# A change to a kernel

A Trainium2 kernel in raw Bass. Each change is traced through the code before it is run; then its result is given, and at the end why.

## The inputs

From the reference program:

~~~python
kernel_name = 'mk_adaln_ffn_d2_seqx_r4_cb9d26'
~~~

The reference program's inputs, by name, type and shape:

~~~text
x: float32 [4, 512, 256]
cond_8: float32 [4, 8]
L0_cond_weight: float32 [8, 256, 256]
L0_cond_mask: float32 [256, 256]
L0_cond_bias: float32 [256]
L0_ffn_router_w: float32 [8, 256]
L0_ffn_expert_weights: float32 [8, 256, 256]
L1_cond_W_base: float32 [256, 256]
L1_cond_b_base: float32 [256]
L1_cond_As: float32 [8, 16, 256]
L1_cond_Bs: float32 [8, 256, 16]
L1_ffn_gate_w: float32 [256, 8]
L1_ffn_exp_gate: float32 [8, 256, 352]
L1_ffn_exp_up: float32 [8, 256, 352]
L1_ffn_exp_down: float32 [8, 352, 256]
L1_ffn_sh_gate: float32 [2, 256, 352]
L1_ffn_sh_up: float32 [2, 256, 352]
L1_ffn_sh_down: float32 [2, 352, 256]
~~~

## The kernel

This version passes the check below. Parts that the changes do not touch are left out, as marked.

~~~python
from contextlib import ExitStack
import concourse.bass as bass
from concourse import mybir
ALU = mybir.AluOpType
ACT = mybir.ActivationFunctionType
AX = mybir.AxisListType
F32 = mybir.dt.float32
F16 = mybir.dt.float16
I32 = mybir.dt.int32
P = 128
HI, LO = 0, 1
PASSES = ((HI, HI), (LO, HI), (HI, LO))
SWB = 64.0
SH0 = SWB
SX = 8.0
SW = 64.0
SWC = 32.0
SH1 = SX * SWC
SA = 512.0
LORA_SCALE = 2.0
EPS_TOPK = 1e-6
FAR = 1e30
def build_program(nc, cond_row, cond_er, xT, x, wc, mask, bias0, router, w0, wbase, bias1, lora_a, lora_b,
                  gate, w1, out):
    _, KT, N = xT.shape
    D = KT * P
    B = cond_er.shape[1]
    G = wc.shape[1]
    E = gate.shape[2]
    S = N // B
    NT = N // P
    TPB = S // P
    PAIRS = E // 2
    PW = 2 * D
    NEXP, WE = w1.shape[1:]
    FT = 3
    F = (WE - FT * D) // (2 * KT)
    FS = [min(P, F - P * f) for f in range(FT)]
    SHARED = NEXP - E
    FLAT = NEXP * WE
    NP = NT
    PIECE = FLAT // NP
    K_TOP = 2
    TILES = (N * K_TOP + E * (P - 1)) // P
    PAD = E // 2
    LOOPS = (TILES - 5) // 2
    TWO = NT // 2
    UN = SHARED * B
    EARLY = B + 1
    YR = 8
    w1_flat = w1.rearrange("p e w -> p (e w)")
    slot_rows = nc.dram_tensor("slot_rows", (TILES * P, 2 * D), F16).ap()
    slot_out = nc.dram_tensor("slot_out", (TILES * P, D), F32).ap()
    with ExitStack() as ctx:
        def sb(name, shape, dt, where=ctx):
            return where.enter_context(nc.sbuf_tensor(name, shape, dt))
        def sem(name):
            return ctx.enter_context(nc.semaphore(name))
        def flat(ap):
            return ap.rearrange("p a b -> p (a b)")
        xs = sb("xs", [P, NT, 2, KT, P], F16)
        hs = sb("hs", [P, 2, KT, N], F16)
        x1 = sb("x1", [P, NT, D], F32)
        w1s = sb("w1s", [P, 2, FLAT], F16)
# ... lines 65 to 67 left out
        ycol = sb("ycol", [P, B * G], F32)
# ... lines 69 to 72 left out
        ident16 = sb("ident16", [P, P], F16)
        before = sb("before", [P, P], F16)
        ones16 = sb("ones16", [P, P], F16)
        zrow = sb("zrow", [P, 2 * D], F16)
        rank_e = sb("rank_e", [P, E], F32)
        tile_no = sb("tile_no", [1, TILES, E], F32)
        t1 = sb("t1", [P, NT, E], F32)
# ... lines 80 to 90 left out
        base = sb("base", [P, E], F32)
        idx = sb("idx", [P, 2, NT], I32)
        tef = sb("tef", [1, TILES], F32)
        te = sb("te", [1, TILES], I32)
        te4 = sb("te4", [1, LOOPS, 4], I32)
        exp_warm = sb("exp_warm", [1, 1], F32)
        l0 = ExitStack()
        w0s = sb("w0s", [P, 2, KT, E * D], F16, l0)
        first = ExitStack()
        wbs = sb("wbs", [P, B, 2, KT, D], F16, first)
        mask_in = sb("mask_in", [P, KT * D], F32, first)
        wacc = sb("wacc", [P, B, KT * D], F32, first)
        first.close()
        second = ExitStack()
# ... lines 105 to 112 left out
        sil = sb("sil", [P, 2, S], F32)
        prod = sb("prod", [P, 2, S], F32)
        acts = sb("acts", [P, 2, FT, 2, S], F16)
        rows = sb("rows", [P, 2, 2 * D], F16)
        rT = sb("rT", [P, 2, 2, KT, P], F16)
        ract = sb("ract", [P, 2, 2, F], F16)
        aT = sb("aT", [P, 2, FT, 2, P], F16)
        yb = sb("yb", [P, 2, D], F32)
        yg = sb("yg", [P, YR, K_TOP, D], F32)
        wc_in = x1[:].rearrange("p a b -> p (a b)").rearrange("p (g w) -> p g w", g=G)
        w0_in = [w1s[:, hl, FLAT - (n + 1) * 2 * KT * PW:FLAT - n * 2 * KT * PW].bitcast(F32)
                 .rearrange("p (k w) -> p k w", k=KT) for hl in range(2) for n in range(2)]
# ... lines 125 to 127 left out
        diag = w1s[:, HI, diag_at:diag_at + 2 * 2 * G * P].bitcast(F32).rearrange("p (b g m) -> p b g m", b=2, g=G)
        bank = [ctx.enter_context(nc.psum_tensor(f"bank{i}", [P, 512], F32)) for i in range(8)]
        bank16 = [b[:].bitcast(F16) for b in bank]
# ... lines 131 to 135 left out
        sm = {n: sem(n) for n in names}
        s_wc = [sem(f"s_wc{c}") for c in range(4)]
        s_xin = [sem(f"s_xin{c}") for c in range(B)]
        s_w0in = [sem(f"s_w0in{c}") for c in range(PAIRS)]
        s_piece = [sem(f"s_piece{c}") for c in range(NP)]
        s_row = [sem(f"s_row{c}") for c in range(2)]
        s_yst = [sem(f"s_yst{c}") for c in range(2)]
        s_yg = [sem(f"s_yg{c}") for c in range(YR)]
        SMALL = 16 * 5
        block = ctx.enter_context(nc.Block())
        def w_gu(hl, e, k, g, f):
            o = e * WE + k * 2 * F + g * F + f * P
            return w1s[:, hl, o:o + FS[f]]
# ... lines 149 to 155 left out
        def turned():
            return bank[6][:, 0:2 * D].rearrange("p (t k n) -> p t k n", t=2, k=KT)
        def known(i):
            return not isinstance(i, int) or 0 <= i < TILES
        def again(i):
            return not isinstance(i, int) or i >= 2
        def landed(i, par):
            return i * 8 + (16 - 8 * par)
        def run_tiles(eng, step, ahead):
            for s in range(-2, 3):
                step(s, s % 2)
            pairs = (TILES - 3 - ahead) // 2
            with eng.Fori(0, pairs) as j:
                step(j * 2 + 3, 1)
                step(j * 2 + 4, 0)
            for s in range(3 + 2 * pairs, TILES + 1):
                step(s, s % 2)
        @block.sync
        def _(sp):
# ... lines 175 to 183 left out
            for c in range(B):
                sp.dma_start(x_in[c], xT[:, :, c * S:(c + 1) * S]).then_inc(s_xin[c], 16)
                sp.dma_start(w0_in[c], w0[:, :, c * PW:(c + 1) * PW]).then_inc(s_w0in[c], 16)
            sp.wait_ge(sm["s_wacc"], 2)
            sp.wait_ge(sm["s_wbp"], 1)
            sp.dma_start(x1[:], x).then_inc(sm["s_xm"], 16)
            sp.wait_ge(sm["s_hlo"], B * KT)
            sp.wait_ge(sm["s_xlo"], B)
            sp.dma_start(la[:], lora_a).then_inc(sm["s_lw"], 16)
            sp.dma_start(lb[:], lora_b).then_inc(sm["s_lw"], 16)
            sp.dma_start(wb_in[:], wbase).then_inc(sm["s_lw"], 16)
            for i in range(NP):
# ... lines 196 to 198 left out
                if i == 3:
                    sp.wait_ge(sm["s_const"], 1)
                    sp.dma_start(slot_rows.rearrange("(i p) w -> p i w", p=P),
                                 zrow[:].unsqueeze(1).to_broadcast([P, TILES, 2 * D])).then_inc(sm["s_zero"], 16)
            def load(i, par):
                sp.dma_start(rows[:, par], slot_rows[bass.ds(i * P, P), :]).then_inc(s_row[par], 16)
            def step(s, par):
                if known(s + 4):
                    sp.wait_ge(sm["s_ra"], s + 3)
                    load(s + 4, par)
                if known(s - 1):
                    sp.wait_ge(sm["s_ry"], s)
                    sp.dma_start(slot_out[bass.ds((s - 1) * P, P), :], yb[:, 1 - par]).then_inc(s_yst[1 - par], 16)
            sp.wait_ge(sm["s_scat"], 16 * K_TOP * NT)
            load(0, 0)
            load(1, 1)
            run_tiles(sp, step, 4)
            for t in range(0, NT, 2):
                sp.wait_ge(sm["s_acc"], (UN - B) * TPB + t + 2)
                sp.wait_ge(sm["s_cmb"], (t + 2) * K_TOP)
                sp.dma_start(out[:, t:t + 2], x1[:, t:t + 2]).then_inc(sm["s_out"], 16)
            sp.wait_ge(sm["s_out"], 16 * TWO)
        @block.gpsimd
        def _(pool):
            done = [0]
            def link(ins):
                done[0] += 1
                ins.then_inc(sm["s_pool"], 1)
                pool.wait_ge(sm["s_pool"], done[0])
            link(nc.gpsimd.memset(ident[:], 0.0))
            link(nc.gpsimd.affine_select(out=ident[:], in_=ident[:], compare_op=ALU.not_equal, fill=1.0, base=0,
                                         pattern=[[-1, P]], channel_multiplier=1))
            nc.gpsimd.memset(zrow[:], 0.0)
            nc.gpsimd.iota(rank_e[:], [[-1, E]], base=E, channel_multiplier=0, allow_small_or_imprecise_dtypes=True)
            nc.gpsimd.iota(tile_no[:], [[1, TILES], [0, E]], base=0, channel_multiplier=0,
                           allow_small_or_imprecise_dtypes=True)
# ... lines 235 to 251 left out
            for i in range(NP):
                pool.wait_ge(sm["s_pcsc"], i + 1)
                nc.gpsimd.tensor_tensor(w1s[:, LO, i * PIECE:(i + 1) * PIECE], piece[:, i % 2],
                                        w1s[:, HI, i * PIECE:(i + 1) * PIECE], ALU.subtract).then_inc(sm["s_pclo"], 1)
            pool.wait_ge(sm["s_zero"], 16)
            pool.wait_ge(sm["s_idx"], 1)
            pool.wait_ge(sm["s_rows"], NT)
            for t in range(NT):
                for k in range(K_TOP):
                    pool.indirect_dma_start(slot_rows, bass.IndirectOffsetOnAxis(idx[:, k, t:t + 1], 0),
                                            xs[:, t].rearrange("p a k n -> p (a k n)"), None).then_inc(sm["s_scat"], 16)
            pool.wait_ge(s_yst[0], 16 * ((TILES + 1) // 2))
            pool.wait_ge(s_yst[1], 16 * (TILES // 2))
            for t in range(NT):
                if t >= YR:
                    pool.wait_ge(sm["s_cmb"], (t - YR + 1) * K_TOP)
                for k in range(K_TOP):
                    pool.indirect_dma_start(yg[:, t % YR, k], None, slot_out,
                                            bass.IndirectOffsetOnAxis(idx[:, k, t:t + 1], 0)).then_inc(s_yg[t % YR], 16)
        @block.scalar
        def _(act):
            def h_hi(layer, c):
                for o in range(KT):
                    i = layer * B * KT + c * KT + o
                    act.wait_ge(sm["s_h"], i + 1)
                    nc.scalar.activation(hs[:, HI, o, c * S:(c + 1) * S], bank[4 + i % 2][:], ACT.Identity,
                                         bias=b_sc[:, layer, o:o + 1]).then_inc(sm["s_hhi"], 1)
            def x_hi(c):
                act.wait_ge(s_xin[c], 16)
                nc.scalar.activation(chunk(c, HI), x_in[c].rearrange("p k (t n) -> p k t n", n=P),
                                     ACT.Copy).then_inc(sm["s_xhi"], 1)
            def wb_hi(b):
                act.wait_ge(sm["s_wacc"], b + 1)
                nc.scalar.activation(flat(wbs[:, b, HI]), wacc[:, b], ACT.Copy).then_inc(sm["s_wbhi"], 1)
            def w0_hi(j):
                act.wait_ge(s_w0in[j], 16)
                nc.scalar.activation(w0s[:, HI, :, j * PW:(j + 1) * PW], w0_in[j], ACT.Copy,
                                     scale=SW).then_inc(sm["s_w0hi"], 1)
                act.wait_ge(sm["s_w0hi"], j + 1)
                nc.scalar.activation(w0_in[j], w0_in[j], ACT.Copy, scale=SW).then_inc(sm["s_w0sc"], 1)
# ... lines 292 to 297 left out
            act.wait_ge(sm["s_small"], SMALL)
            nc.scalar.activation(rs[:, :, HI], rin[:], ACT.Copy, scale=SW).then_inc(sm["s_rsp"], 1)
            x_hi(0)
            x_hi(1)
            wb_hi(0)
            wb_hi(1)
            x_hi(2)
            wb_hi(2)
            h_hi(0, 0)
            wb_hi(3)
            x_hi(3)
            h_hi(0, 1)
            w0_hi(0)
            h_hi(0, 2)
            w0_hi(1)
            h_hi(0, 3)
            nc.scalar.activation(exp_warm[:], ident[0:1, 0:1], ACT.Exp)
            def exps(n, tiles, scale):
                act.wait_ge(sm["s_exq"], n + 1)
                nc.scalar.activation(ex[:, tiles], ex[:, tiles], ACT.Exp, scale=scale).then_inc(sm["s_exp"], 1)
            exps(0, slice(0, NT // 2), 1.0 / (SH0 * SW))
            w0_hi(2)
            w0_hi(3)
            act.wait_ge(sm["s_xm"], 16)
            act.wait_ge(sm["s_r0"], 1)
            def add_bias(t):
                nc.scalar.activation(x1[:, t], x1[:, t], ACT.Identity, bias=BIAS[:, t:t + 1]).then_inc(sm["s_bias"], 1)
            def tr_hi(m):
                act.wait_ge(sm["s_tr"], m + 1)
                nc.scalar.activation(xs[:, 2 * m:2 * m + 2, HI], turned(), ACT.Copy, scale=SX).then_inc(sm["s_trhi"], 1)
            def copy_rows(c, tiles=(0, TPB - 1)):
                for t in range(c * TPB + tiles[0], c * TPB + tiles[1] + 1):
                    act.wait_ge(sm["s_rt"], t + 1)
                    nc.scalar.activation(xs[:, t].rearrange("p a k n -> p (a k n)"), bank16[4 + t % 2][:, 0:2 * D],
                                         ACT.Copy).then_inc(sm["s_rows"], 1)
            def split_piece(i):
                act.wait_ge(s_piece[i], 16)
# ... lines 335 to 361 left out
            def shared_act(i):
                u, f = i // FT, i % FT
                M = FS[f]
# ... lines 365 to 387 left out
            def step(s, par):
                i, q = s + 1, 1 - par
                if known(i):
                    act.wait_ge(sm["s_rg"], i + 1)
                    if again(i):
                        act.wait_ge(sm["s_rprod"], i - 1)
                    nc.scalar.activation(sil[:, q, 0:F], bank[2 * q][:, 0:F], ACT.Silu,
                                         scale=1.0 / (SH1 * SW)).then_inc(sm["s_rsil"], 1)
                    act.wait_ge(sm["s_rprod"], i + 1)
                    if again(i):
                        act.wait_ge(sm["s_rc"], i - 1)
                    nc.scalar.activation(ract[:, q, HI], prod[:, q, 0:F], ACT.Copy).then_inc(sm["s_rhi"], 1)
                i = s - 1
                if known(i):
                    act.wait_ge(sm["s_rd"], i + 1)
                    if again(i):
                        act.wait_ge(s_yst[q], landed(i - 2, q))
                    nc.scalar.activation(yb[:, q], bank[6 + q][:, 0:D], ACT.Copy).then_inc(sm["s_ry"], 1)
            act.wait_ge(sm["s_prod"], EARLY * FT)
            run_tiles(act, step, 1)
            act.wait_ge(sm["s_rprod"], TILES)
            for i in range(EARLY * FT, UN * FT):
                shared_act(i)
        @block.vector
        def _(dve):
            done = [0]
            def link(ins):
                done[0] += 1
                ins.then_inc(sm["s_dve"], 1)
                dve.wait_ge(sm["s_dve"], done[0])
            def h_lo(layer, c):
                for o in range(KT):
                    i = layer * B * KT + c * KT + o
                    dve.wait_ge(sm["s_hhi"], i + 1)
                    nc.vector.scalar_tensor_tensor(hs[:, LO, o, c * S:(c + 1) * S], bank[4 + i % 2][:],
                                                   b_sc[:, layer, o:o + 1], hs[:, HI, o, c * S:(c + 1) * S],
                                                   ALU.add, ALU.subtract).then_inc(sm["s_hlo"], 1)
            def masked(b):
                src = wacc[:, b] if b < 2 else bank[4 + b][:]
                if b == 2:
                    dve.wait_ge(sm["s_wbp"], 1)
                nc.vector.scalar_tensor_tensor(wacc[:, b], src, SWB, mask_in[:], ALU.mult,
                                               ALU.mult).then_inc(sm["s_wacc"], 1)
            def wb_lo(b):
                dve.wait_ge(sm["s_wbhi"], b + 1)
                nc.vector.tensor_tensor(flat(wbs[:, b, LO]), wacc[:, b], flat(wbs[:, b, HI]),
                                        ALU.subtract).then_inc(sm["s_wblo"], 1)
# ... lines 435 to 454 left out
            wb_lo(0)
            dve.wait_ge(sm["s_rsp"], 1)
            nc.vector.scalar_tensor_tensor(rs[:, :, LO].rearrange("p a k e -> p a (k e)"),
                                           rin[:].rearrange("p a k e -> p a (k e)"), SW,
                                           rs[:, :, HI].rearrange("p a k e -> p a (k e)"),
                                           ALU.mult, ALU.subtract).then_inc(sm["s_rsp"], 1)
            masked(2)
            wb_lo(1)
            masked(3)
            wb_lo(2)
            h_lo(0, 0)
# ... lines 466 to 479 left out
            def largest(tiles):
                top(lg[:, tiles], M1, oh1, tiles)
                nc.vector.tensor_tensor(ex[:, tiles], lg[:, tiles], each(M1, tiles), ALU.subtract).then_inc(sm["s_exq"], 1)
            def second(tiles):
                link(nc.vector.scalar_tensor_tensor(t2[:, tiles], oh1[:, tiles], -FAR, lg[:, tiles], ALU.mult, ALU.add))
                top(t2[:, tiles], M2, oh2, tiles)
                link(nc.vector.tensor_tensor(t1[:, tiles], oh1[:, tiles], oh2[:, tiles], ALU.add))
            def shares0(half, tiles):
                dve.wait_ge(sm["s_exp"], half + 1)
                link(nc.vector.tensor_tensor(t1[:, tiles], ex[:, tiles], t1[:, tiles], ALU.mult))
                link(nc.vector.tensor_reduce(S2[:, tiles], t1[:, tiles], AX.X, ALU.add))
                link(nc.vector.tensor_reduce(SUM[:, tiles], ex[:, tiles], AX.X, ALU.add))
                link(nc.vector.scalar_tensor_tensor(S2[:, tiles], SUM[:, tiles], EPS_TOPK, S2[:, tiles], ALU.mult, ALU.add))
                link(nc.vector.reciprocal(REC[:, tiles], S2[:, tiles]))
                link(nc.vector.tensor_scalar(REC[:, tiles], REC[:, tiles], 1.0 / (SH0 * SW), None, ALU.mult))
                link(nc.vector.tensor_tensor(coef[:, tiles], t1[:, tiles], each(REC, tiles), ALU.mult))
                link(nc.vector.tensor_tensor(t1[:, tiles], t1[:, tiles], coef[:, tiles], ALU.mult))
                link(nc.vector.tensor_reduce(S2[:, tiles], t1[:, tiles], AX.X, ALU.add))
                link(nc.vector.reciprocal(SUM[:, tiles], SUM[:, tiles]))
                nc.vector.scalar_tensor_tensor(BIAS[:, tiles], S2[:, tiles], SH0 * SW, SUM[:, tiles], ALU.mult,
                                               ALU.mult).then_inc(sm["s_r0"], 1)
            def take_logits(layer, half, tiles):
                dve.wait_ge(sm["s_log"], 4 if layer else half + 1)
                at = bank[6 + layer][:, tiles.start * E:tiles.stop * E].rearrange("p (t e) -> p t e", e=E)
                ins = nc.vector.tensor_copy(lg[:, tiles], at)
                ins.then_inc(sm["s_lg"], 1)
                dve.wait_ge(sm["s_lg"], 2 * layer + half + 1)
            HALVES = [slice(0, NT // 2), slice(NT // 2, NT)]
            ALL = slice(0, NT)
            dve.wait_ge(sm["s_const"], 1)
            take_logits(0, 0, HALVES[0])
            h_lo(0, 2)
            largest(HALVES[0])
            h_lo(0, 3)
            second(HALVES[0])
            take_logits(0, 1, HALVES[1])
            shares0(0, HALVES[0])
            def tr_lo(m):
                dve.wait_ge(sm["s_trhi"], m + 1)
                nc.vector.scalar_tensor_tensor(xs[:, 2 * m:2 * m + 2, LO], turned(), SX, xs[:, 2 * m:2 * m + 2, HI],
                                               ALU.mult, ALU.subtract).then_inc(sm["s_trlo"], 1)
# ... lines 521 to 577 left out
            def slots():
                rank = bank[6][:, 0:NT * E].rearrange("p (t e) -> p t e", t=NT)
                dve.wait_ge(sm["s_rank"], 1)
                link(nc.vector.tensor_scalar(cnt[:], bank[6][:, NT * E:NT * E + E], float(P - 1), None, ALU.add))
                link(nc.vector.tensor_scalar(cnt[:], cnt[:], 7, None, ALU.arith_shift_right))
                link(nc.vector.tensor_copy(scan[:, 0, PAD:], cnt[:]))
                for i, d in enumerate((1, 2, 4)):
                    a, b = scan[:, i % 2], scan[:, (i + 1) % 2]
                    link(nc.vector.tensor_tensor(b[:, PAD:], a[:, PAD:], a[:, PAD - d:PAD - d + E], ALU.add))
                upto = scan[:, 1, PAD:]
                link(nc.vector.tensor_tensor(base[:], upto, cnt[:], ALU.subtract))
                link(nc.vector.scalar_tensor_tensor(t2[:], per_expert(base[:]), float(P), rank, ALU.mult, ALU.add))
                link(nc.vector.tensor_tensor(t1[:], oh1[:], t2[:], ALU.mult))
                link(nc.vector.tensor_reduce(W1, t1[:], AX.X, ALU.add))
                link(nc.vector.tensor_tensor(t1[:], oh2[:], t2[:], ALU.mult))
                link(nc.vector.tensor_reduce(W2, t1[:], AX.X, ALU.add))
                nc.vector.tensor_copy(idx[:], st[:, 7:9]).then_inc(sm["s_idx"], 1)
# ... lines 595 to 604 left out
            def shared_dve(i):
                u, f = i // FT, i % FT
                M = FS[f]
# ... lines 608 to 621 left out
            def accumulate(u, combined=0):
                if combined:
                    dve.wait_ge(sm["s_cmb"], combined * K_TOP)
                for q in range(TPB):
                    i = u * TPB + q
                    t = (u % B) * TPB + q
                    dve.wait_ge(sm["s_dn"], i + 1)
                    nc.vector.scalar_tensor_tensor(x1[:, t], down_bank(u, q)[:, 0:D], 1.0 / (SA * SW), x1[:, t],
                                                   ALU.mult, ALU.add).then_inc(sm["s_acc"], 1)
            def combine(tiles, units):
                dve.wait_ge(sm["s_acc"], units * TPB)
                for t in tiles:
                    dve.wait_ge(s_yg[t % YR], 16 * K_TOP * (t // YR + 1))
                    for k, w in enumerate((W1, W2)):
                        if k:
                            dve.wait_ge(sm["s_cmb"], t * K_TOP + k)
                        nc.vector.scalar_tensor_tensor(x1[:, t], yg[:, t % YR, k], w[:, t:t + 1], x1[:, t],
                                                       ALU.mult, ALU.add).then_inc(sm["s_cmb"], 1)
            for i in range(EARLY * FT):
                shared_dve(i)
                if i == 2:
                    take_logits(1, 0, ALL)
                    largest(ALL)
                if i == 3:
                    second(ALL)
                    nc.vector.tensor_copy(sel16[:, NT:], t1[:]).then_inc(sm["s_sel"], 1)
                if i >= FT and i % FT == 2:
                    accumulate(i // FT - 1)
                if i == 5:
                    slots()
                if i == 6:
                    tile_experts()
            accumulate(EARLY - 1)
            def step(s, par):
                i, q = s - 1, 1 - par
                if known(i):
                    dve.wait_ge(sm["s_rc"], i + 1)
                    if again(i):
                        dve.wait_ge(sm["s_rd"], i - 1)
                    n = FT - 1
                    nc.vector.tensor_copy(aT[:, q, 0:n].rearrange("p f a n -> p (f a n)").bitcast(F32),
                                          bank[5][:, 0:n * P])
                    nc.vector.tensor_copy(aT[0:FS[n], q, n].rearrange("p a n -> p (a n)").bitcast(F32),
                                          bank[5][0:FS[n], n * P:FT * P]).then_inc(sm["s_rcx"], 1)
                i = s + 2
                if known(i):
                    dve.wait_ge(sm["s_ra"], i + 1)
                    if again(i):
                        dve.wait_ge(sm["s_ru"], i - 1)
                    nc.vector.tensor_copy(rT[:, par].rearrange("p a k n -> p (a k n)").bitcast(F32),
                                          bank[4][:, 0:D]).then_inc(sm["s_rx"], 1)
                i = s + 1
                if known(i):
                    dve.wait_ge(sm["s_ru"], i + 1)
                    dve.wait_ge(sm["s_rsil"], i + 1)
                    nc.vector.scalar_tensor_tensor(prod[:, q, 0:F], bank[2 * q + 1][:, 0:F], SA / (SH1 * SW),
                                                   sil[:, q, 0:F], ALU.mult, ALU.mult).then_inc(sm["s_rprod"], 1)
                    dve.wait_ge(sm["s_rhi"], i + 1)
                    nc.vector.tensor_tensor(ract[:, q, LO], prod[:, q, 0:F], ract[:, q, HI],
                                            ALU.subtract).then_inc(sm["s_rlo"], 1)
# ... lines 682 to 684 left out
            START = EARLY * FT + 2
# ... lines 686 to 697 left out
        def _(pe):
# ... lines 699 to 704 left out
            for g in range(G):
                if g % 2 == 0:
                    pe.wait_ge(s_wc[g // 2], 16)
                for b in range(2):
                    pe.wait_ge(sm["s_diag"], 2 * g + b + 1)
                    mm = nc.tensor.matmul(bank[6 + b][:], diag[:, b, g], wc_in[:, g], start=(g == 0), stop=(g == G - 1))
            mm.then_inc(sm["s_wbp"], 1)
            def project(layer, c):
                w = wbs if layer == 0 else wls
                for o in range(KT):
                    i = layer * B * KT + c * KT + o
                    if i >= 2:
                        pe.wait_ge(sm["s_hlo"], i - 1)
                    group(bank[4 + i % 2][:].rearrange("p (t n) -> p t n", n=P),
                          [(w[:, c, a, k, o * P:(o + 1) * P], xs[:, c * TPB:(c + 1) * TPB, b, k])
                           for k in range(KT) for a, b in PASSES], "s_h")
            def logits(layer, c):
                pe.wait_ge(sm["s_hlo"], (layer * B + c + 1) * KT)
                for t in range(c * TPB, (c + 1) * TPB):
                    mm = group(bank[6 + layer][:, t * E:(t + 1) * E],
                               [(hs[:, a, k, t * P:(t + 1) * P], rs[:, layer, b, k, :])
                                for k in range(KT) for a, b in PASSES])
                if c % 2 == 1:
                    mm.then_inc(sm["s_log"], 1)
            for c in range(B):
                pe.wait_ge(sm["s_xlo"], c + 1)
                pe.wait_ge(sm["s_wblo"], c + 1)
                project(0, c)
                if c >= 1:
                    if c == 1:
                        pe.wait_ge(sm["s_rsp"], 2)
                        pe.wait_ge(sm["s_wacc"], 3)
                    if c == 3:
                        pe.wait_ge(sm["s_lg"], 1)
                    logits(0, c - 1)
            logits(0, B - 1)
            def lora(b):
                pe.wait_ge(sm["s_lbw"], b + 1)
                if b >= 1:
                    pe.wait_ge(sm["s_wlf"], b)
                for k in range(KT):
                    mm = nc.tensor.matmul(bank[7][:, k * D:(k + 1) * D], la[:, k * P:(k + 1) * P], lbw[:, b % 2],
                                          start=True, stop=True)
                mm.then_inc(sm["s_lora"], 1)
            def transposes(m):
                pe.wait_ge(sm["s_comb"], (m + 1) * 2 * E)
                if m == 0:
                    pe.wait_ge(sm["s_lg"], 2)
                else:
                    pe.wait_ge(sm["s_trlo"], m)
                for a in range(2):
                    for k in range(KT):
                        o = (a * KT + k) * P
                        mm = nc.tensor.transpose(bank[6][:, o:o + P], x1[:, 2 * m + a, k * P:(k + 1) * P], ident[:])
                mm.then_inc(sm["s_tr"], 1)
# ... lines 760 to 775 left out
            for m in range(TWO):
                for j in range(PAIRS):
# ... lines 778 to 783 left out
                        t = 2 * m + a
                        group(bank[n % 4][:], [(hs[:, x, k, t * P:(t + 1) * P], w0s[:, y, k, j * PW:(j + 1) * PW])
                                               for k in range(KT) for x, y in PASSES], "s_ffn")
                    if j == 0 and m < B:
                        lora(m)
                    if j == 1 and m >= 1:
                        transposes(m - 1)
# ... lines 791 to 801 left out
            def down(u, parts=(range(FT),)):
                e = u // B
                for part in parts:
                    pe.wait_ge(sm["s_alo"], u * FT + part[-1] + 1)
                    for q in range(TPB):
                        i = u * TPB + q
                        if part[0] == 0:
                            if u == 0 and q >= 2:
                                pe.wait_ge(sm["s_acc"], i - 1)
                            if u == 1:
                                pe.wait_ge(sm["s_acc"], min(i - 1, TPB))
                                pe.wait_ge(sm["s_idx"], 1)
                            if u >= 2:
                                pe.wait_ge(sm["s_acc"], i + 1 - TPB)
                        for f in part:
                            for n, (a, b) in enumerate(PASSES):
                                mm = nc.tensor.matmul(down_bank(u, q)[:, 0:D],
                                                      acts[0:FS[f], u % 2, f, a, q * P:(q + 1) * P], w_dn(b, e, f),
                                                      start=(f == 0 and n == 0), stop=(f == FT - 1 and n == 2))
                        if part[-1] == FT - 1:
                            mm.then_inc(sm["s_dn"], 1)
            LAST = (range(FT - 1), range(FT - 1, FT))
            def gate_up(i):
                u, f = i // FT, i % FT
                c, e = u % B, u // B
                if i % (B * FT) == 0:
                    pe.wait_ge(sm["s_pclo"], -(-(e + 1) * WE // PIECE))
                if i >= 2:
                    pe.wait_ge(sm["s_prod"], i - 1)
                else:
                    pe.wait_ge(sm["s_comb"], NT * E - 4 + 4 * i)
                for g in range(2):
                    mm = group(bank[2 * (i % 2) + g][0:FS[f]], [(w_gu(a, e, k, g, f), hs[:, b, k, c * S:(c + 1) * S])
                                                               for k in range(KT) for a, b in PASSES])
                mm.then_inc(sm["s_gu"], 1)
            def ranks():
# ... lines 838 to 843 left out
                for t in range(NT, 2 * NT):
                    mm = nc.tensor.matmul(bank[6][:, NT * E:NT * E + E], ones16[:], sel[:, t * E:(t + 1) * E],
                                          start=(t == NT), stop=(t == 2 * NT - 1))
                mm.then_inc(sm["s_rank"], 1)
            for i in range(EARLY * FT):
                gate_up(i)
                if i == 0:
                    transposes(TWO - 1)
                if i == 1:
# ... lines 853 to 860 left out
                if i >= FT and i % FT == 2:
                    if i == FT + 2:
                        pe.wait_ge(sm["s_rows"], NT)
                    down(i // FT - 1)
            down(EARLY - 1, LAST)
            def experts(ap):
                return nc.values_load_multi_w_load_instructions(
                    ap, engines=(nc.tensor.engine,), min_val=SHARED * WE, max_val=(NEXP - 1) * WE,
                    skip_runtime_bounds_check_because="the table's entries are clamped where it is made")[1]
            def step(s, par, down_at, gate_at):
                q = 1 - par
                i = s + 2
                if known(i):
                    pe.wait_ge(s_row[par], landed(i, par))
                    if isinstance(i, int) and i == 1:
                        pe.wait_ge(sm["s_rx"], i)
                    for a in range(2):
                        for k in range(KT):
                            o = (a * KT + k) * P
                            mm = nc.tensor.transpose(bank16[4][:, o:o + P], rows[:, par, o:o + P], ident16[:])
                    mm.then_inc(sm["s_ra"], 1)
                i = s - 1
                if known(i):
                    pe.wait_ge(sm["s_rcx"], i + 1)
                    if again(i):
                        pe.wait_ge(sm["s_ry"], i - 1)
                    group(bank[6 + q][:, 0:D],
                          [(aT[0:FS[f], q, f, a], w1s[0:FS[f], b, bass.ds(down_at + (KT * 2 * F + f * D), D)])
                           for f in range(FT) for a, b in PASSES], "s_rd")
                i = s
                if known(i):
                    pe.wait_ge(sm["s_rlo"], i + 1)
                    for f in range(FT):
                        for a in range(2):
                            o = (2 * f + a) * P
                            mm = nc.tensor.transpose(bank16[5][0:FS[f], o:o + P],
                                                     ract[:, par, a, f * P:f * P + FS[f]], ident16[:])
                    mm.then_inc(sm["s_rc"], 1)
                i = s + 2
                if known(i):
                    pe.wait_ge(sm["s_rx"], i + 1)
                    for g, done in enumerate(("s_rg", "s_ru")):
                        group(bank[2 * par + g][:, 0:F],
                              [(rT[:, par, a, k], w1s[:, b, bass.ds(gate_at + (k * 2 + g) * F, F)])
                               for k in range(KT) for a, b in PASSES], done)
            pe.wait_ge(sm["s_acc"], EARLY * TPB)
            pe.wait_ge(sm["s_idx"], 2)
            places = experts(te[0:1, 0:5])
            for s in range(-2, 3):
                step(s, s % 2, places[s - 1] if s >= 1 else None, places[s + 2])
            with pe.Fori(0, LOOPS) as j:
# ... lines 912 to 914 left out
            places = experts(te[0:1, TILES - 3:TILES])
            for s in range(3 + 2 * LOOPS, TILES + 1):
                step(s, s % 2, places[s - 1 - (TILES - 3)], None)
            pe.wait_ge(sm["s_rcx"], TILES)
            pe.wait_ge(sm["s_rprod"], TILES)
            for i in range(EARLY * FT, UN * FT):
                gate_up(i)
                if i % FT == 2 and i // FT - 1 >= EARLY:
                    down(i // FT - 1)
            down(UN - 1, LAST)
def kernel(x, cond_8, L0_cond_weight, L0_cond_mask, L0_cond_bias, L0_ffn_router_w, L0_ffn_expert_weights,
# ... lines 926 to 930 left out
    Bb, S, D = x.shape
    N, KT = Bb * S, D // P
    E, R, _ = L1_cond_As.shape
    F = L1_ffn_exp_gate.shape[2]
# ... lines 935 to 967 left out
    aps = {n: nc.dram_tensor(n, a.shape, mybir.dt.from_np(a.dtype), kind="ExternalInput").ap()
           for n, a in ins.items()}
    out = nc.dram_tensor("out", (P, N // P, D), F32, kind="ExternalOutput").ap()
# ... lines 971 to 974 left out
~~~

## The check

Each version is built for the chip and then run in the instruction-level simulator with its race detector on. The run must end, and the outputs must be finite and agree with the reference within bounds. A version can fail by a data race, a semaphore race, a deadlock, NaN or inf, wrong values, a read of memory that it has not written, or a refusal by the build. The simulator fills memory that was never written with NaN and refuses most reads of bytes that still belong to an earlier tile.

## Change 1, to the kernel above

~~~diff
--- before.py
+++ after.py
@@ -47,10 +47,11 @@
     TWO = NT // 2
     UN = SHARED * B
     EARLY = B + 1
-    YR = 8
+    G2 = G - 3
+    ROW = 2 * D + 2
     w1_flat = w1.rearrange("p e w -> p (e w)")
-    slot_rows = nc.dram_tensor("slot_rows", (TILES * P, 2 * D), F16).ap()
-    slot_out = nc.dram_tensor("slot_out", (TILES * P, D), F32).ap()
+    slot_rows = nc.dram_tensor("slot_rows", (TILES * P, ROW), F16).ap()
+    results = nc.dram_tensor("results", (P + K_TOP * N, D), F32).ap()
     with ExitStack() as ctx:
         def sb(name, shape, dt, where=ctx):
             return where.enter_context(nc.sbuf_tensor(name, shape, dt))
@@ -58,7 +59,7 @@
             return ctx.enter_context(nc.semaphore(name))
         def flat(ap):
             return ap.rearrange("p a b -> p (a b)")
-        xs = sb("xs", [P, NT, 2, KT, P], F16)
+        xrow = sb("xrow", [P, NT, ROW], F16)
         hs = sb("hs", [P, 2, KT, N], F16)
         x1 = sb("x1", [P, NT, D], F32)
         w1s = sb("w1s", [P, 2, FLAT], F16)
@@ -73,7 +74,7 @@
         ident16 = sb("ident16", [P, P], F16)
         before = sb("before", [P, P], F16)
         ones16 = sb("ones16", [P, P], F16)
-        zrow = sb("zrow", [P, 2 * D], F16)
+        zrow = sb("zrow", [P, ROW], F16)
         rank_e = sb("rank_e", [P, E], F32)
         tile_no = sb("tile_no", [1, TILES, E], F32)
         t1 = sb("t1", [P, NT, E], F32)
@@ -94,6 +95,8 @@
         te = sb("te", [1, TILES], I32)
         te4 = sb("te4", [1, LOOPS, 4], I32)
         exp_warm = sb("exp_warm", [1, 1], F32)
+        xs = xrow[:, :, 0:2 * D].rearrange("p t (a k n) -> p t a k n", a=2, k=KT)
+        place = xrow[:, :, 2 * D:ROW].bitcast(I32)
         l0 = ExitStack()
         w0s = sb("w0s", [P, 2, KT, E * D], F16, l0)
         first = ExitStack()
@@ -113,12 +116,13 @@
         sil = sb("sil", [P, 2, S], F32)
         prod = sb("prod", [P, 2, S], F32)
         acts = sb("acts", [P, 2, FT, 2, S], F16)
-        rows = sb("rows", [P, 2, 2 * D], F16)
+        rows = sb("rows", [P, 2, ROW], F16)
         rT = sb("rT", [P, 2, 2, KT, P], F16)
         ract = sb("ract", [P, 2, 2, F], F16)
         aT = sb("aT", [P, 2, FT, 2, P], F16)
         yb = sb("yb", [P, 2, D], F32)
-        yg = sb("yg", [P, YR, K_TOP, D], F32)
+        yg = sb("yg", [P, 2, K_TOP, TPB, D], F32)
+        ids = sb("ids", [P, 2], I32)
         wc_in = x1[:].rearrange("p a b -> p (a b)").rearrange("p (g w) -> p g w", g=G)
         w0_in = [w1s[:, hl, FLAT - (n + 1) * 2 * KT * PW:FLAT - n * 2 * KT * PW].bitcast(F32)
                  .rearrange("p (k w) -> p k w", k=KT) for hl in range(2) for n in range(2)]
@@ -139,8 +143,9 @@
         s_w0in = [sem(f"s_w0in{c}") for c in range(PAIRS)]
         s_piece = [sem(f"s_piece{c}") for c in range(NP)]
         s_row = [sem(f"s_row{c}") for c in range(2)]
-        s_yst = [sem(f"s_yst{c}") for c in range(2)]
-        s_yg = [sem(f"s_yg{c}") for c in range(YR)]
+        s_ids = [sem(f"s_ids{c}") for c in range(2)]
+        s_put = [sem(f"s_put{c}") for c in range(2)]
+        s_yg = [sem(f"s_yg{c}") for c in range(B)]
         SMALL = 16 * 5
         block = ctx.enter_context(nc.Block())
         def w_gu(hl, e, k, g, f):
@@ -184,11 +189,10 @@
             for c in range(B):
                 sp.dma_start(x_in[c], xT[:, :, c * S:(c + 1) * S]).then_inc(s_xin[c], 16)
                 sp.dma_start(w0_in[c], w0[:, :, c * PW:(c + 1) * PW]).then_inc(s_w0in[c], 16)
-            sp.wait_ge(sm["s_wacc"], 2)
+            sp.wait_ge(sm["s_wacc"], 3)
             sp.wait_ge(sm["s_wbp"], 1)
             sp.dma_start(x1[:], x).then_inc(sm["s_xm"], 16)
-            sp.wait_ge(sm["s_hlo"], B * KT)
-            sp.wait_ge(sm["s_xlo"], B)
+            sp.wait_ge(sm["s_h"], B * KT)
             sp.dma_start(la[:], lora_a).then_inc(sm["s_lw"], 16)
             sp.dma_start(lb[:], lora_b).then_inc(sm["s_lw"], 16)
             sp.dma_start(wb_in[:], wbase).then_inc(sm["s_lw"], 16)
@@ -199,20 +203,31 @@
                 if i == 3:
                     sp.wait_ge(sm["s_const"], 1)
                     sp.dma_start(slot_rows.rearrange("(i p) w -> p i w", p=P),
-                                 zrow[:].unsqueeze(1).to_broadcast([P, TILES, 2 * D])).then_inc(sm["s_zero"], 16)
+                                 zrow[:].unsqueeze(1).to_broadcast([P, TILES, ROW])).then_inc(sm["s_zero"], 16)
             def load(i, par):
                 sp.dma_start(rows[:, par], slot_rows[bass.ds(i * P, P), :]).then_inc(s_row[par], 16)
             def step(s, par):
                 if known(s + 4):
                     sp.wait_ge(sm["s_ra"], s + 3)
                     load(s + 4, par)
-                if known(s - 1):
-                    sp.wait_ge(sm["s_ry"], s)
-                    sp.dma_start(slot_out[bass.ds((s - 1) * P, P), :], yb[:, 1 - par]).then_inc(s_yst[1 - par], 16)
+                if known(s):
+                    if again(s):
+                        sp.wait_ge(s_put[par], landed(s - 2, par))
+                    sp.dma_start(ids[:, par:par + 1].bitcast(F16),
+                                 slot_rows[bass.ds(s * P, P), 2 * D:ROW]).then_inc(s_ids[par], 16)
             sp.wait_ge(sm["s_scat"], 16 * K_TOP * NT)
             load(0, 0)
             load(1, 1)
             run_tiles(sp, step, 4)
+            sp.wait_ge(s_put[0], 16 * ((TILES + 1) // 2))
+            sp.wait_ge(s_put[1], 16 * (TILES // 2))
+            for c in range(B):
+                if c >= 2:
+                    sp.wait_ge(sm["s_cmb"], (c - 1) * TPB * K_TOP)
+                for k in range(K_TOP):
+                    at = P + k * N + c * S
+                    sp.dma_start(yg[:, c % 2, k], results[at:at + S, :].rearrange("(t p) d -> p t d", p=P)
+                                 ).then_inc(s_yg[c], 16)
             for t in range(0, NT, 2):
                 sp.wait_ge(sm["s_acc"], (UN - B) * TPB + t + 2)
                 sp.wait_ge(sm["s_cmb"], (t + 2) * K_TOP)
@@ -228,7 +243,9 @@
             link(nc.gpsimd.memset(ident[:], 0.0))
             link(nc.gpsimd.affine_select(out=ident[:], in_=ident[:], compare_op=ALU.not_equal, fill=1.0, base=0,
                                          pattern=[[-1, P]], channel_multiplier=1))
-            nc.gpsimd.memset(zrow[:], 0.0)
+            nc.gpsimd.memset(zrow[:, 0:2 * D], 0.0)
+            nc.gpsimd.iota(zrow[:, 2 * D:ROW].bitcast(I32), [[0, 1]], base=0, channel_multiplier=1)
+            nc.gpsimd.iota(place, [[P, NT], [0, 1]], base=P, channel_multiplier=1)
             nc.gpsimd.iota(rank_e[:], [[-1, E]], base=E, channel_multiplier=0, allow_small_or_imprecise_dtypes=True)
             nc.gpsimd.iota(tile_no[:], [[1, TILES], [0, E]], base=0, channel_multiplier=0,
                            allow_small_or_imprecise_dtypes=True)
@@ -255,19 +272,21 @@
                                         w1s[:, HI, i * PIECE:(i + 1) * PIECE], ALU.subtract).then_inc(sm["s_pclo"], 1)
             pool.wait_ge(sm["s_zero"], 16)
             pool.wait_ge(sm["s_idx"], 1)
-            pool.wait_ge(sm["s_rows"], NT)
-            for t in range(NT):
-                for k in range(K_TOP):
+            for k in range(K_TOP):
+                if k:
+                    pool.wait_ge(sm["s_scat"], 16 * NT)
+                    link(nc.gpsimd.iota(place, [[P, NT], [0, 1]], base=P + N, channel_multiplier=1))
+                for t in range(NT):
+                    if not k:
+                        pool.wait_ge(sm["s_rows"], t + 1)
                     pool.indirect_dma_start(slot_rows, bass.IndirectOffsetOnAxis(idx[:, k, t:t + 1], 0),
-                                            xs[:, t].rearrange("p a k n -> p (a k n)"), None).then_inc(sm["s_scat"], 16)
-            pool.wait_ge(s_yst[0], 16 * ((TILES + 1) // 2))
-            pool.wait_ge(s_yst[1], 16 * (TILES // 2))
-            for t in range(NT):
-                if t >= YR:
-                    pool.wait_ge(sm["s_cmb"], (t - YR + 1) * K_TOP)
-                for k in range(K_TOP):
-                    pool.indirect_dma_start(yg[:, t % YR, k], None, slot_out,
-                                            bass.IndirectOffsetOnAxis(idx[:, k, t:t + 1], 0)).then_inc(s_yg[t % YR], 16)
+                                            xrow[:, t], None).then_inc(sm["s_scat"], 16)
+            for i in range(TILES):
+                q = i % 2
+                pool.wait_ge(s_ids[q], landed(i, q))
+                pool.wait_ge(sm["s_ry"], i + 1)
+                pool.indirect_dma_start(results, bass.IndirectOffsetOnAxis(ids[:, q:q + 1], 0),
+                                        yb[:, q], None).then_inc(s_put[q], 16)
         @block.scalar
         def _(act):
             def h_hi(layer, c):
@@ -302,21 +321,21 @@
             wb_hi(0)
             wb_hi(1)
             x_hi(2)
+            x_hi(3)
             wb_hi(2)
             h_hi(0, 0)
             wb_hi(3)
-            x_hi(3)
+            w0_hi(0)
             h_hi(0, 1)
-            w0_hi(0)
+            w0_hi(1)
             h_hi(0, 2)
-            w0_hi(1)
+            w0_hi(2)
             h_hi(0, 3)
             nc.scalar.activation(exp_warm[:], ident[0:1, 0:1], ACT.Exp)
             def exps(n, tiles, scale):
                 act.wait_ge(sm["s_exq"], n + 1)
                 nc.scalar.activation(ex[:, tiles], ex[:, tiles], ACT.Exp, scale=scale).then_inc(sm["s_exp"], 1)
             exps(0, slice(0, NT // 2), 1.0 / (SH0 * SW))
-            w0_hi(2)
             w0_hi(3)
             act.wait_ge(sm["s_xm"], 16)
             act.wait_ge(sm["s_r0"], 1)
@@ -328,7 +347,7 @@
             def copy_rows(c, tiles=(0, TPB - 1)):
                 for t in range(c * TPB + tiles[0], c * TPB + tiles[1] + 1):
                     act.wait_ge(sm["s_rt"], t + 1)
-                    nc.scalar.activation(xs[:, t].rearrange("p a k n -> p (a k n)"), bank16[4 + t % 2][:, 0:2 * D],
+                    nc.scalar.activation(xrow[:, t, 0:2 * D], bank16[4 + t % 2][:, 0:2 * D],
                                          ACT.Copy).then_inc(sm["s_rows"], 1)
             def split_piece(i):
                 act.wait_ge(s_piece[i], 16)
@@ -401,7 +420,7 @@
                 if known(i):
                     act.wait_ge(sm["s_rd"], i + 1)
                     if again(i):
-                        act.wait_ge(s_yst[q], landed(i - 2, q))
+                        act.wait_ge(s_put[q], landed(i - 2, q))
                     nc.scalar.activation(yb[:, q], bank[6 + q][:, 0:D], ACT.Copy).then_inc(sm["s_ry"], 1)
             act.wait_ge(sm["s_prod"], EARLY * FT)
             run_tiles(act, step, 1)
@@ -423,9 +442,7 @@
                                                    b_sc[:, layer, o:o + 1], hs[:, HI, o, c * S:(c + 1) * S],
                                                    ALU.add, ALU.subtract).then_inc(sm["s_hlo"], 1)
             def masked(b):
-                src = wacc[:, b] if b < 2 else bank[4 + b][:]
-                if b == 2:
-                    dve.wait_ge(sm["s_wbp"], 1)
+                src = bank[7][:] if b == 3 else wacc[:, b]
                 nc.vector.scalar_tensor_tensor(wacc[:, b], src, SWB, mask_in[:], ALU.mult,
                                                ALU.mult).then_inc(sm["s_wacc"], 1)
             def wb_lo(b):
@@ -458,8 +475,16 @@
                                            rin[:].rearrange("p a k e -> p a (k e)"), SW,
                                            rs[:, :, HI].rearrange("p a k e -> p a (k e)"),
                                            ALU.mult, ALU.subtract).then_inc(sm["s_rsp"], 1)
+            wb_lo(1)
+            for g in range(G2, G):
+                y = ycol[:, 2 * G + g:2 * G + g + 1]
+                if g == G2:
+                    link(nc.vector.tensor_scalar(wacc[:, 2], wc_in[:, g], y, None, ALU.mult))
+                else:
+                    link(nc.vector.scalar_tensor_tensor(wacc[:, 2], wc_in[:, g], y, wacc[:, 2], ALU.mult, ALU.add))
+            dve.wait_ge(sm["s_wbp"], 1)
+            link(nc.vector.tensor_tensor(wacc[:, 2], wacc[:, 2], bank[6][:], ALU.add))
             masked(2)
-            wb_lo(1)
             masked(3)
             wb_lo(2)
             h_lo(0, 0)
@@ -510,10 +535,10 @@
             take_logits(0, 0, HALVES[0])
             h_lo(0, 2)
             largest(HALVES[0])
+            second(HALVES[0])
             h_lo(0, 3)
-            second(HALVES[0])
+            shares0(0, HALVES[0])
             take_logits(0, 1, HALVES[1])
-            shares0(0, HALVES[0])
             def tr_lo(m):
                 dve.wait_ge(sm["s_trhi"], m + 1)
                 nc.vector.scalar_tensor_tensor(xs[:, 2 * m:2 * m + 2, LO], turned(), SX, xs[:, 2 * m:2 * m + 2, HI],
@@ -631,25 +656,25 @@
             def combine(tiles, units):
                 dve.wait_ge(sm["s_acc"], units * TPB)
                 for t in tiles:
-                    dve.wait_ge(s_yg[t % YR], 16 * K_TOP * (t // YR + 1))
+                    c, q = t // TPB, t % TPB
+                    dve.wait_ge(s_yg[c], 16 * K_TOP)
                     for k, w in enumerate((W1, W2)):
                         if k:
                             dve.wait_ge(sm["s_cmb"], t * K_TOP + k)
-                        nc.vector.scalar_tensor_tensor(x1[:, t], yg[:, t % YR, k], w[:, t:t + 1], x1[:, t],
+                        nc.vector.scalar_tensor_tensor(x1[:, t], yg[:, c % 2, k, q], w[:, t:t + 1], x1[:, t],
                                                        ALU.mult, ALU.add).then_inc(sm["s_cmb"], 1)
             for i in range(EARLY * FT):
                 shared_dve(i)
                 if i == 2:
                     take_logits(1, 0, ALL)
                     largest(ALL)
-                if i == 3:
                     second(ALL)
                     nc.vector.tensor_copy(sel16[:, NT:], t1[:]).then_inc(sm["s_sel"], 1)
                 if i >= FT and i % FT == 2:
                     accumulate(i // FT - 1)
+                if i == 4:
+                    slots()
                 if i == 5:
-                    slots()
-                if i == 6:
                     tile_experts()
             accumulate(EARLY - 1)
             def step(s, par):
@@ -706,8 +731,10 @@
                 if g % 2 == 0:
                     pe.wait_ge(s_wc[g // 2], 16)
                 for b in range(2):
-                    pe.wait_ge(sm["s_diag"], 2 * g + b + 1)
-                    mm = nc.tensor.matmul(bank[6 + b][:], diag[:, b, g], wc_in[:, g], start=(g == 0), stop=(g == G - 1))
+                    if b == 1 or g < G2:
+                        pe.wait_ge(sm["s_diag"], 2 * g + b + 1)
+                        mm = nc.tensor.matmul(bank[6 + b][:], diag[:, b, g], wc_in[:, g], start=(g == 0),
+                                              stop=(g == (G - 1 if b else G2 - 1)))
             mm.then_inc(sm["s_wbp"], 1)
             def project(layer, c):
                 w = wbs if layer == 0 else wls
@@ -730,14 +757,11 @@
                 pe.wait_ge(sm["s_xlo"], c + 1)
                 pe.wait_ge(sm["s_wblo"], c + 1)
                 project(0, c)
-                if c >= 1:
-                    if c == 1:
-                        pe.wait_ge(sm["s_rsp"], 2)
-                        pe.wait_ge(sm["s_wacc"], 3)
-                    if c == 3:
-                        pe.wait_ge(sm["s_lg"], 1)
+                if c == 1:
+                    pe.wait_ge(sm["s_rsp"], 2)
+                    pe.wait_ge(sm["s_wacc"], 3)
+                if c == 1 or c == 2:
                     logits(0, c - 1)
-            logits(0, B - 1)
             def lora(b):
                 pe.wait_ge(sm["s_lbw"], b + 1)
                 if b >= 1:
@@ -784,7 +808,11 @@
                         t = 2 * m + a
                         group(bank[n % 4][:], [(hs[:, x, k, t * P:(t + 1) * P], w0s[:, y, k, j * PW:(j + 1) * PW])
                                                for k in range(KT) for x, y in PASSES], "s_ffn")
-                    if j == 0 and m < B:
+                    if m == 0 and j == 1:
+                        pe.wait_ge(sm["s_lg"], 1)
+                        logits(0, 2)
+                        logits(0, 3)
+                    if m < B and j == (m == 0):
                         lora(m)
                     if j == 1 and m >= 1:
                         transposes(m - 1)
@@ -845,7 +873,14 @@
                     mm = nc.tensor.matmul(bank[6][:, NT * E:NT * E + E], ones16[:], sel[:, t * E:(t + 1) * E],
                                           start=(t == NT), stop=(t == 2 * NT - 1))
                 mm.then_inc(sm["s_rank"], 1)
+            def experts(ap):
+                return nc.values_load_multi_w_load_instructions(
+                    ap, engines=(nc.tensor.engine,), min_val=SHARED * WE, max_val=(NEXP - 1) * WE,
+                    skip_runtime_bounds_check_because="the table's entries are clamped where it is made")[1]
             for i in range(EARLY * FT):
+                if i == EARLY * FT - 1:
+                    pe.wait_ge(sm["s_idx"], 2)
+                    places = experts(te[0:1, 0:5])
                 gate_up(i)
                 if i == 0:
                     transposes(TWO - 1)
@@ -863,10 +898,6 @@
                         pe.wait_ge(sm["s_rows"], NT)
                     down(i // FT - 1)
             down(EARLY - 1, LAST)
-            def experts(ap):
-                return nc.values_load_multi_w_load_instructions(
-                    ap, engines=(nc.tensor.engine,), min_val=SHARED * WE, max_val=(NEXP - 1) * WE,
-                    skip_runtime_bounds_check_because="the table's entries are clamped where it is made")[1]
             def step(s, par, down_at, gate_at):
                 q = 1 - par
                 i = s + 2
@@ -904,8 +935,6 @@
                               [(rT[:, par, a, k], w1s[:, b, bass.ds(gate_at + (k * 2 + g) * F, F)])
                                for k in range(KT) for a, b in PASSES], done)
             pe.wait_ge(sm["s_acc"], EARLY * TPB)
-            pe.wait_ge(sm["s_idx"], 2)
-            places = experts(te[0:1, 0:5])
             for s in range(-2, 3):
                 step(s, s % 2, places[s - 1] if s >= 1 else None, places[s + 2])
             with pe.Fori(0, LOOPS) as j:
@@ -915,10 +944,14 @@
             places = experts(te[0:1, TILES - 3:TILES])
             for s in range(3 + 2 * LOOPS, TILES + 1):
                 step(s, s % 2, places[s - 1 - (TILES - 3)], None)
+                if s == TILES - 2:
+                    gate_up(EARLY * FT)
             pe.wait_ge(sm["s_rcx"], TILES)
-            pe.wait_ge(sm["s_rprod"], TILES)
             for i in range(EARLY * FT, UN * FT):
-                gate_up(i)
+                if i > EARLY * FT:
+                    if i == EARLY * FT + 1:
+                        pe.wait_ge(sm["s_rprod"], TILES)
+                    gate_up(i)
                 if i % FT == 2 and i // FT - 1 >= EARLY:
                     down(i // FT - 1)
             down(UN - 1, LAST)
~~~

### Trace

1. The hunks, in order.
 - Constants: `YR` goes; `G2 = G - 3`, `ROW = 2*D + 2`; DRAM `slot_rows` widens, `slot_out` becomes `results` with `P + K_TOP*N` rows.
 - Buffers: `xs` becomes a view of `xrow` and `place` its last two F16 as one I32; `zrow` and `rows` widen; `yg` is reshaped; `ids` is new.
 - Semaphores: `s_ids`, `s_put`, and `s_yg` with B entries; `s_yst` goes.
 - SP: waits before `x1` and `la`; id loads; dense result loads.
 - Pool: iotas, two-pass row scatter, a result scatter per tile.
 - ACT: `x_hi(3)` and `w0_hi` earlier; `s_put` guards `yb`.
 - DVE: three groups of `wacc[:,2]`; `second`, `shares0`, `slots`, `tile_experts` move; `combine` is reindexed.
 - PE: shorter bank 6 sum, delayed `logits(0,2..3)`, `lora(0)`, early `experts`, early `gate_up(15)`.

2. Sizes. `hs` chunks fill a 512-column bank, so S=512 and TPB=4. `turned()` spans 2D F32 columns with k folded at KT, so D=256, KT=2. B=4 chunks index `s_w0in` (PAIRS), giving E=8; N=2048, NT=16. The view `wc_in` has 4096/G = 512 columns, so G=8, G2=5. TILES = (4096+1016)//128 = 39, LOOPS=17.

3. Is `place` a legal view? A row is 514 F16 = 1028 bytes and the id starts at byte 1024. Both are multiples of 4, meeting the Trainium skill's SBUF rule on operand start alignment. Iota patterns `[[P,NT],[0,1]]` give [P,16,1], and `[[0,1]]` gives [P,1]. `yg` was 8·2·256·4 = 16384 bytes and is 2·2·4·256·4 = 16384 now; other growth is about 84 bytes. Ids are at most 4223, so no F16 half looks like NaN.

4. Who orders the unlinked iotas? `zrow` is read by SP after `s_const`. `place` is read after Pool waits `s_idx`, which DVE raises after its own `s_const` wait. Where Pool raises `s_const` is left out, but the unlinked `rank_e` and `tile_no` iotas right after these rest on the same signal.

5. `wacc[:,2]`: PE sums g=0..4 in bank 6 with `stop` at g=4; DVE sums g=5,6,7 from `wc_in` with `ycol[:,16+g]`, each linked. Then `dve.wait_ge(sm["s_wbp"], 1)` precedes the bank 6 add, one PSUM input only. `masked(2)` scales `wacc`, `masked(3)` reads bank 7, as `4+b` did. Could x overwrite `wc_in` meanwhile? SP now waits `s_wacc` 3, after the last such read. `logits(0,0)` overwrites bank 6 only after `s_wacc` 3 as well.

6. SP's `s_h >= 8` replaces `s_hlo` and `s_xlo`. The eighth layer-0 group follows PE's waits for `s_xlo` 4 and `s_wblo` 4, so readers of `wbs`, `wacc` and `mask_in` are finished. The locations of `wb_in` and `x_in` are left out.

7. Delayed logits. PE runs `logits(0,1)` after project(0,2), raising `s_log` to 1. FFN m=0 uses banks 0..3 once each and tiles 0,1, whose `hs` values chunk 0 already supplied. After j=1 it waits `s_lg` 1 and does chunks 2,3; `s_log` becomes 2. DVE does `h_lo(0,3)` before `take_logits(0,1)`, so `s_hlo` 8 is reachable. `shares0` needs only `s_exp` 1, from ACT after `h_hi(0,3)`. The w0 low-part writer is left out. `j == (m == 0)` gives one `lora` per m<4; bank 7 was read long before.

8. `slots()` moves from after `shared_dve(5)` to after `shared_dve(4)`, hence before `accumulate(0)`. PE's `down(0)` at i=5 needs `s_acc` 1 at q=2. If `ranks()` came only at PE i=6, a cycle would follow; its call is in left-out lines 853 to 860, ahead of `down` in the body, so a call at i≤5 avoids that cycle. The printed code does not settle the trip. Its input moves earlier too: `s_sel` now follows i=2. `tile_experts` stays after `slots`, and PE waits `s_idx` 2 before `experts`.

9. Row scatter. For k=0, t needs `s_rows` t+1. For k=1, `s_scat` 256 means exactly all 16 DMAs landed, then the linked iota rewrites `place` to 128+2048+128t+p. SP starts at 512. Zero fill is before both, by `s_zero`.

10. Id ring. SP step s fills `ids[:,s%2]` after `s_put[par] >= landed(s-2,par)`: s=2 needs 16, s=3 needs 16, s=34 needs 272, s=38 needs 304. Pool tile 38 waits `s_ids[0]` 320 and `s_ry` 39. Two id loads of one parity never overlap, since the later waits for the put that followed the earlier. ACT's `yb` reuse waits the same put. At s=39 `known(s)` is false.

11. Does this ring deadlock? SP step s waits put s-2, which needs PE's down product at step s-1. That step transposes row tile s+1, loaded at SP step s-3. Pool put i needs the id load at SP step i, hence `s_ra` i+3, from PE's step i, whose rows were loaded at step i-2. Every dependency points backwards.

12. Results. Padding rows carry id p, real ones P+kN+token, so indices are unique inside one DMA, as the Trainium skill's DMA rules for indirect scatter demand. Across DMAs: tiles 37 and 38 may both be all padding, as 39 is an upper bound. Put 38 waits `s_ry` 39, which orders put 36, not put 37. Both may then write `results` rows 0..127 unordered. Those rows are never read and hold zeros, since their inputs are zero, so values cannot suffer. It is a true unordered overlap in DRAM. The 32 `slot_rows` scatters also run unordered, on distinct rows, so their passing does not show how colliding indirect writes are judged.

13. Correction on how large step 12 is: counts decide used tiles. With 4096 assignments the sum of eight ceilings is usually near 36, so several tail tiles likely collide. It remains the main exposure for the race detector.

14. Result loads. SP waits `s_put` 320 and 304, all 39 puts. Chunk c reads rows 128+kN+512c.., `(t p)` matching token 128t+p. For c=2 it waits `s_cmb` 8, c=3 waits 16: the slot's readers are done. `combine` waits `s_yg[c]` 32. Rows of every token and k are written.

15. Early `gate_up(15)` at s=37 writes banks 2,3. Their last user is tile 37; step 37 waits `s_rlo` 38, raised after `prod` read bank 3 and `s_rsil` 38 covered bank 2. Tile 38 holds banks 0,1, freed by `s_rprod` 39 before `gate_up(16)`. `s_prod` 14 is already met, and no group is issued twice.

16. Weighing: the printed waits close values, buffer reuse and the new rings. First in rank among risks is the junk-row overlap of step 12, then the unseen `ranks()` trip of step 8. The riskiest SBUF access, rewriting `ids`, is closed by `sp.wait_ge(s_put[par], landed(s - 2, par))`. The forecast is a pass, with a data race as the main alternative.

Verdict before the run: it passes the check (chance of passing: 66 in 100).

### Result

The version failed with a data race.

~~~text
RaceCondition: Single-core race (core 0)
WRITE(results) without proper synchronization with prior op WRITE(results) that updates s_put1 to 304, but this WRITE only waited on s_put1 >= 288. Both are SDMA packets (numbered per (queue, engine) ring, over the whole run, in the order their producers registered them): prior is packet #69 on SWDGE queue 0 (qPoolDynamic) engine 0; current is packet #70 on SWDGE queue 0 (qPoolDynamic) engine 0: same ring (engine 0), but no packet from #69 up to (not including) #70 carries DMB or WB, and a bit on the later packet itself orders nothing before it. Remedy: DMB or WB on the earlier packet (or one  [cut]
Prior Instruction I-612 :  PL DMACopy out=[dt.float32@results_set:[[256, 4224], [1, 256]]] in=[dt.float32@yb_set+256:[[512, 128], [1, 256]], dt.int32@ids_set+1:[[2, 128], [1, 1]], R[Pool_last_index_610]] queue=qPoolDynamic mode=Copy oob_is_err=True cce_op=AluOpType.bypass single_packet=False ant_dge_precooked=False  update:S[s_put1]+=16
Current Instruction I-617 :  PL DMACopy out=[dt.float32@results_set:[[256, 4224], [1, 256]]] in=[dt.float32@yb_set:[[512, 128], [1, 256]], dt.int32@ids_set:[[2, 128], [1, 1]], R[Pool_last_index_615]] queue=qPoolDynamic mode=Copy oob_is_err=True cce_op=AluOpType.bypass single_packet=False ant_dge_precooked=False  update:S[s_put0]+=16
~~~

## Trying a fix

Step 12 found it. The prior write is tile 37, raising `s_put1` to 16·19 = 304; the current one is tile 38, which knows only 16·18 = 288, tile 35. A put must wait for the put before it; the message's remedy is cut.

~~~diff
--- before.py
+++ after.py
@@ -286,4 +286,6 @@
                 pool.wait_ge(s_ids[q], landed(i, q))
                 pool.wait_ge(sm["s_ry"], i + 1)
+                if i >= 1:
+                    pool.wait_ge(s_put[1 - q], landed(i - 1, 1 - q))
                 pool.indirect_dma_start(results, bass.IndirectOffsetOnAxis(ids[:, q:q + 1], 0),
                                         yb[:, q], None).then_inc(s_put[q], 16)
~~~

Before tile 38, `landed(37, 1)` is 304, exactly the missing count; tile 1 needs `s_put[0]` 16. Each awaited put was already issued by Pool, so the wait adds no cycle, and the next increment of that semaphore is issued after it. No space changes. The remaining risk is a later fault that this one hid, in the dense result loads, the left-out `combine` calls or the early `gate_up(15)`; their printed waits look closed. Chance of passing: 87 in 100.

The patched version passed the check.

The run confirms that ordering each put after the one before clears the race, and no second fault shows; the patched version was not run on a chip. The patch cures the fault and gives up overlap between neighbouring puts, also where two tiles share no padding row. "A put must wait for the put before it" is too strong: separate junk rows for the two parities would also part such neighbours.

## Why change 1 failed

Two writes to one DRAM row need an order. The Trainium skill's DMA page states the rule: the writes of one ring are not ordered by the ring, and a kernel author's ordering is a wait for the completion semaphore. By the printed code a chip would not be harmed: SP reads `results` from row P upward. Before the change, `slot_out[bass.ds((s - 1) * P, P), :]` gave each tile its own rows.

The trace in hindsight. Step 16 went wrong. Step 12 had the mechanism and called it "a true unordered overlap in DRAM", and step 13 even found tail collisions likely. Step 16 still forecast a pass, though the stated check fails a version for a data race, whatever the values.

Step 12 was also too narrow: partly filled tiles hold padding ids too, so two adjacent tiles with padding at the same partition can collide even when they are not both all padding. Tiles two apart are ordered by the id ring. The message names only the last pair.

Step 12's remark that the `slot_rows` scatters do not show how colliding writes are judged was right, but it left the doubt open where the check's wording closes it. It was wrong that all 32 of them run unordered: `pool.wait_ge(sm["s_scat"], 16 * NT)` puts the second 16 after the first 16, as step 9 says, and only the 16 of one pass are unordered among themselves. Step 8's unseen `ranks()` trip is no fault in this input: the patched version has it unchanged and passes. Step 7's "once each" holds only for the groups through `j` = 1: four pairs and two tiles make eight groups on four banks in the whole of `m` = 0.

To carry over. When padding rows of several scatters are sent to shared junk rows, check that each scatter is ordered after the full completion of every earlier one that can hit the same row. Values that are never read excuse the chip's result, not the race check.
